# A change to a kernel

A Trainium2 kernel in Tile. Each change is traced through the code before it is run; then its result is given, and at the end why.

## The inputs

From the reference program:

~~~python
kernel_name = 'mk_adaln_ffn_d1_seqx_r4_cd39a7'
~~~

The reference program's inputs, by name, type and shape:

~~~text
x: float32 [64, 64, 512]
itok_B_1_198: int32 [64]
L0_cond_weights: float32 [200, 64, 64]
L0_ffn_w_up: float32 [1024, 512]
L0_ffn_w_down: float32 [512, 1024]
~~~

## The kernel

This version passes the check below.

~~~python
from contextlib import ExitStack
import concourse.bass as bass
import concourse.tile as tile
from concourse import mybir
from concourse.masks import make_identity
from concourse._compat import with_exitstack
F32 = mybir.dt.float32
BF16 = mybir.dt.bfloat16
I32 = mybir.dt.int32
AF = mybir.ActivationFunctionType
ALU = mybir.AluOpType
AX = mybir.AxisListType
PSUM = bass.MemoryType.PSUM
F16 = mybir.dt.float16
P = 128
EPS = 1e-5
QB = 127.0
HALF = 1536.0
MAGIC = 12582912.0 + 0x6600
@with_exitstack
def adaln_ffn_kernel(
    ctx: ExitStack,
    tc: tile.TileContext,
    x: bass.AP,
    cond: bass.AP,
    cw: bass.AP,
    w_up: bass.AP,
    w_down: bass.AP,
    had: bass.AP,
    out: bass.AP,
):
    nc = tc.nc
    B, C, T = x.shape
    D = cw.shape[2]
    FF = w_up.shape[0]
    assert C == D == 64 and w_up.shape[1] == T
    NJ = T // P
    NF = FF // P
    NS = B * C // P
    SPG = 4
    TOK = SPG * P
    assert NJ == 4 and NF == 8 and NS % SPG == 0
    c1 = float(T) ** -0.5
    c2 = float(FF) ** -0.5
    xv = x.rearrange("(s b) c t -> s (b c) t", b=2)
    xcv = x.rearrange("(s b) c (a t) -> s (c a) b t", b=2, a=2)
    ov = out.rearrange("(s b) c t -> s (b c) t", b=2)
    cwv = cw.rearrange("s c d -> (s c) d")
    const = ctx.enter_context(tc.tile_pool(name="const", bufs=1))
    xcpool = ctx.enter_context(tc.tile_pool(name="xcpool", bufs=6))
    xrpool = ctx.enter_context(tc.tile_pool(name="xrpool", bufs=4))
    wpool = ctx.enter_context(tc.tile_pool(name="wpool", bufs=6))
    work = ctx.enter_context(tc.tile_pool(name="work", bufs=3))
    small = ctx.enter_context(tc.tile_pool(name="small", bufs=4))
    tokpool = ctx.enter_context(tc.tile_pool(name="tokpool", bufs=16))
    gpool = ctx.enter_context(tc.tile_pool(name="gpool", bufs=2))
    ps = ctx.enter_context(tc.tile_pool(name="ps", bufs=4, space=PSUM))
    pst = ctx.enter_context(tc.tile_pool(name="pst", bufs=2, space=PSUM))
    psz = ctx.enter_context(tc.tile_pool(name="psz", bufs=1, space=PSUM))
    hm = const.tile([P, P], F32, tag="hm")
    ident = const.tile([P, P], F16, tag="ident")
    ones = const.tile([P, P], F32, tag="ones")
    nc.vector.memset(ones, 1.0)
    cnd = const.tile([P, B], I32, tag="cnd")
    nc.sync.dma_start(cnd, cond.rearrange("(o n) -> o n", o=1).broadcast_to([P, B]))
    part_i = const.tile([P, 1], I32, tag="part_i")
    nc.gpsimd.iota(part_i, pattern=[[0, 1]], base=0, channel_multiplier=1)
    a_i = const.tile([P, 1], I32, tag="a_i")
    nc.vector.tensor_scalar(a_i, part_i, 1, None, ALU.bitwise_and)
    row_i = const.tile([P, 1], I32, tag="row_i")
    nc.vector.tensor_scalar(row_i, part_i, 1, None, ALU.logical_shift_right)
    row_f = const.tile([P, 1], F32, tag="row_f")
    nc.vector.tensor_copy(row_f, row_i)
    idx = const.tile([P, B], I32, tag="idx")
    nc.vector.tensor_scalar(idx, cnd, float(C), row_f, ALU.mult, ALU.add)
    sgn = const.tile([P, 1], F32, tag="sgn")
    nc.vector.tensor_scalar(sgn, a_i, -2.0, 1.0, ALU.mult, ALU.add)
    xc, xr, w2 = {}, {}, {}
    def load(s):
        xc[s] = xcpool.tile([P, 2, T // 2], F32, tag="xc", name=f"xc_{s}")
        nc.sync.dma_start(xc[s], xcv[s])
        w2[s] = wpool.tile([P, 2, P], F32, tag="w2", name=f"w2_{s}")
        for b in range(2):
            i = 2 * s + b
            nc.gpsimd.indirect_dma_start(
                out=w2[s][:, b, :D],
                out_offset=None,
                in_=cwv,
                in_offset=bass.IndirectOffsetOnAxis(ap=idx[:, i : i + 1], axis=0),
            )
    def load_residual(s):
        xr[s] = xrpool.tile([P, T], F32, tag="xr", name=f"xr_{s}")
        nc.sync.dma_start(xr[s], xv[s])
    wuT = const.tile([P, NJ, FF], BF16, tag="wuT")
    wdT = const.tile([P, NF, T], BF16, tag="wdT")
    CH = 4
    wraw = {}
    def load_weight(name, w):
        n, k = w.shape
        wraw[name] = gpool.tile([P, n // P, k], F32, tag="ga", name=f"raw_{name}")
        wv = w.rearrange("(a p) k -> p a k", p=P)
        na = n // P // CH
        for i in range(CH):
            sl = slice(i * na, (i + 1) * na)
            nc.sync.dma_start(wraw[name][:, sl], wv[:, sl])
    def weight_quant(name, wT):
        raw = wraw[name]
        na, k = raw.shape[1] // CH, raw.shape[2]
        part = small.tile([P, CH], F32, tag="part", name=f"part_{name}")
        for i in range(CH):
            nc.vector.tensor_reduce(
                part[:, i : i + 1],
                raw[:, i * na : (i + 1) * na].rearrange("p a k -> p (a k)"),
                AX.X,
                ALU.add,
                apply_absolute_value=True,
            )
        tot = ps.tile([P, 512], F32, tag="ps", name=f"tot_{name}")
        nc.tensor.matmul(tot[:, :CH], ones, part, start=True, stop=True)
        mean = small.tile([P, 1], F32, tag="mean", name=f"mean_{name}")
        nc.vector.tensor_reduce(mean, tot[:, :CH], AX.X, ALU.add)
        scale = const.tile([P, 1], F32, tag=f"scale_{name}", name=f"scale_{name}")
        nc.vector.tensor_scalar(scale, mean, 1.0 / (CH * na * P * k), EPS, ALU.mult, ALU.max)
        inv = small.tile([P, 1], F32, tag="inv", name=f"inv_{name}")
        nc.vector.reciprocal(inv, scale)
        for i in range(CH):
            sl = raw[:, i * na : (i + 1) * na]
            r = work.tile([P, na, k], F32, tag="wr", name=f"wr_{name}_{i}")
            nc.vector.tensor_scalar(r, sl, inv, MAGIC, ALU.mult, ALU.add)
            t = work.tile([P, na, k], F32, tag="wt", name=f"wt_{name}_{i}")
            nc.vector.tensor_scalar(t, r, MAGIC + 1.0, MAGIC - 1.0, ALU.min, ALU.max)
            tv = halves(t.rearrange("p a k -> p (a k)"))
            for a in range(na):
                pt = pst.tile([P, NF, P], F16, tag="pst", name=f"pt_{name}_{i}_{a}")
                for c in range(k // P):
                    o = a * k + c * P
                    nc.tensor.transpose(pt[:, c, :], tv[:, o : o + P], ident)
                f = i * na + a
                unhalf(wT[:, :, f * P : (f + 1) * P], pt[:, : k // P, :])
        return scale
    xb, yT, r1, qT = {}, {}, {}, {}
    tt, e2, kd = {}, {}, {}
    ga, g2, r2, q2T, osc = {}, {}, {}, {}, {}
    def halves(r):
        return r.bitcast(F16).rearrange("p (n h) -> p n h", h=2)[:, :, 0]
    def unhalf(dst, src):
        nc.scalar.activation(dst, src, AF.Copy, bias=-HALF)
    def butterfly(engine, dst, src):
        engine.tensor_tensor(dst[0], src[0], src[1], ALU.add)
        engine.tensor_tensor(dst[1], src[0], src[1], ALU.subtract)
    def prepare(s):
        xb[s] = work.tile([P, 2, 2, P], F32, tag="xb", name=f"xb_{s}")
        v = xc[s].rearrange("p b (j q) -> p b j q", j=2)
        butterfly(nc.gpsimd, [xb[s][:, :, i] for i in range(2)], [v[:, :, i] for i in range(2)])
        nc.gpsimd.tensor_scalar(w2[s][:, :, D:], w2[s][:, :, :D], sgn, 1.0, ALU.mult, ALU.mult)
    def condition(s):
        py = ps.tile([P, 2, 2, 2, D], F32, tag="ps", name=f"py_{s}")
        for b in range(2):
            for j in range(2):
                nc.tensor.matmul(
                    py[:, b, j].rearrange("p a d -> p (a d)"),
                    xb[s][:, b, j, :],
                    w2[s][:, b, :],
                    start=True,
                    stop=True,
                )
        yT[s] = work.tile([P, 4, 2, D], F32, tag="yT", name=f"yT_{s}")
        nc.scalar.copy(
            yT[s].rearrange("p c b d -> p b c d"), py.rearrange("p b j a d -> p b (j a) d")
        )
    def quantize(pz, n, qs, name):
        r = work.tile([P, n], F32, tag=f"r{n}", name=f"r_{name}")
        nc.scalar.activation(r, pz, AF.Copy, bias=MAGIC, scale=qs)
        return r
    def transform1(s):
        pz = ps.tile([P, T], F32, tag="ps", name=f"pz_{s}")
        for c in range(NJ):
            a, j = divmod(c, 2)
            nc.tensor.matmul(
                pz[:, c * P : (c + 1) * P],
                yT[s][:, j * 2 + a].rearrange("p b d -> p (b d)"),
                hm,
                start=True,
                stop=True,
            )
        am = small.tile([P, 1], F32, tag="am1", name=f"am1_{s}")
        nc.vector.tensor_reduce(am, pz, AX.X, ALU.max, apply_absolute_value=True)
        tt[s] = small.tile([P, 1], F32, tag="tt", name=f"tt_{s}")
        nc.vector.tensor_scalar(tt[s], am, 1.0 / QB, EPS / (QB * c1), ALU.mult, ALU.max)
        qs = small.tile([P, 1], F32, tag="qs1", name=f"qs1_{s}")
        nc.vector.reciprocal(qs, tt[s])
        r1[s] = quantize(pz, T, qs, f"1_{s}")
        e2[s] = tokpool.tile([P, 1], F32, tag="e2", name=f"e2_{s}")
        nc.gpsimd.tensor_scalar(e2[s], qs, qs, ke, ALU.mult, ALU.mult)
        kd[s] = tokpool.tile([P, 1], F32, tag="kd", name=f"kd_{s}")
        nc.gpsimd.tensor_scalar(kd[s], tt[s], tt[s], kc, ALU.mult, ALU.mult)
    def transpose1(s):
        g, p = divmod(s, SPG)
        if p == 0:
            qT[g] = gpool.tile([P, NJ, TOK], BF16, tag="qT", name=f"qT_{g}")
        pt = pst.tile([P, NF, P], F16, tag="pst", name=f"pt1_{s}")
        rv = halves(r1[s])
        for j in range(NJ):
            nc.tensor.transpose(pt[:, j, :], rv[:, j * P : (j + 1) * P], ident)
        unhalf(qT[g][:, :, p * P : (p + 1) * P], pt[:, :NJ, :])
    gf = {}
    def up(g, f):
        ph = ps.tile([P, TOK], F32, tag="ps", name=f"ph_{g}_{f}")
        for j in range(NJ):
            nc.tensor.matmul(
                ph, wuT[:, j, f * P : (f + 1) * P], qT[g][:, j, :], start=(j == 0), stop=(j == NJ - 1)
            )
        nc.scalar.activation(ph, ph, AF.Relu)
        gf[f] = work.tile([P, TOK], F32, tag="gf", bufs=4, name=f"gf_{g}_{f}")
        nc.scalar.activation(gf[f], ph, AF.Square)
    def mix_pair(g, f):
        if f == 0:
            ga[g] = gpool.tile([P, NF, TOK], F32, tag="ga", name=f"ga_{g}")
        h = NF // 2
        butterfly(nc.vector, [ga[g][:, f], ga[g][:, f + h]], [gf[f], gf[f + h]])
    def mix(s):
        g, p = divmod(s, SPG)
        v = ga[g][:, :, p * P : (p + 1) * P].rearrange("p (a b c) q -> p a b c q", a=2, b=2)
        gb = work.tile([P, NF, P], F32, tag="gb", name=f"gb_{s}")
        vb = gb.rearrange("p (a b c) q -> p a b c q", a=2, b=2)
        butterfly(nc.vector, [vb[:, :, i] for i in range(2)], [v[:, :, i] for i in range(2)])
        g2[s] = work.tile([P, NF, P], F32, tag="g2", name=f"g2_{s}")
        vb = gb.rearrange("p (a c) q -> p a c q", c=2)
        v2 = g2[s].rearrange("p (a c) q -> p a c q", c=2)
        butterfly(nc.vector, [v2[:, :, i] for i in range(2)], [vb[:, :, i] for i in range(2)])
    def transform2(s):
        pz = psz.tile([P, NF, P], F32, tag="psz", name=f"pz2_{s}")
        for f in range(NF):
            nc.tensor.matmul(pz[:, f, :], g2[s][:, f, :], hm, start=True, stop=True)
        pz = pz.rearrange("p f q -> p (f q)")
        am = small.tile([P, 1], F32, tag="am2", name=f"am2_{s}")
        nc.vector.tensor_reduce(am, pz, AX.X, ALU.max, apply_absolute_value=True)
        t2 = small.tile([P, 1], F32, tag="t2", name=f"t2_{s}")
        nc.vector.tensor_scalar(t2, am, 1.0 / QB, e2[s], ALU.mult, ALU.max)
        qs = small.tile([P, 1], F32, tag="qs2", name=f"qs2_{s}")
        nc.vector.reciprocal(qs, t2)
        r2[s] = quantize(pz, FF, qs, f"2_{s}")
        osc[s] = small.tile([P, 1], F32, tag="osc", name=f"osc_{s}")
        nc.gpsimd.tensor_scalar(osc[s], t2, kd[s], sd, ALU.mult, ALU.mult)
    def transpose2(s):
        pt = pst.tile([P, NF, P], F16, tag="pst", name=f"pt2_{s}")
        rv = halves(r2[s])
        for f in range(NF):
            nc.tensor.transpose(pt[:, f, :], rv[:, f * P : (f + 1) * P], ident)
        q2T[s] = work.tile([P, NF, P], BF16, tag="q2T", name=f"q2T_{s}")
        unhalf(q2T[s], pt)
    def down(s):
        po = ps.tile([P, T], F32, tag="ps", name=f"po_{s}")
        for f in range(NF):
            nc.tensor.matmul(po, q2T[s][:, f, :], wdT[:, f, :], start=(f == 0), stop=(f == NF - 1))
        ot = work.tile([P, T], F32, tag="ot", name=f"ot_{s}")
        nc.vector.scalar_tensor_tensor(ot, po, osc[s], xr[s], ALU.mult, ALU.add)
        nc.sync.dma_start(ov[s], ot)
    HEAD = SPG
    LOADS = 4
    load(0)
    nc.sync.dma_start(hm, had)
    make_identity(nc, ident)
    load(1)
    load_weight("up", w_up)
    for s in range(2, HEAD + LOADS):
        load(s)
    load_weight("down", w_down)
    su = weight_quant("up", wuT)
    ku = const.tile([P, 1], F32, tag="ku")
    nc.vector.tensor_scalar(ku, su, c1 * c2**0.5, None, ALU.mult)
    kc = const.tile([P, 1], F32, tag="kc")
    nc.vector.tensor_scalar(kc, ku, ku, None, ALU.mult)
    ke = const.tile([P, 1], F32, tag="ke")
    nc.vector.reciprocal(ke, kc)
    nc.vector.tensor_scalar(ke, ke, EPS / QB, None, ALU.mult)
    for s in range(HEAD):
        prepare(s)
        condition(s)
        transform1(s)
        transpose1(s)
    prepare(HEAD)
    condition(HEAD)
    sd = weight_quant("down", wdT)
    def valid(s):
        return 0 <= s < NS
    for k in range(NS + SPG + 3):
        g, p = divmod(k, SPG)
        ld, ah, mx, tr, dn = k + HEAD + LOADS, k + HEAD, k - SPG, k - SPG - 1, k - SPG - 2
        if valid(ld):
            load(ld)
        if valid(mx):
            load_residual(mx)
        if valid(tr):
            transform2(tr)
        if valid(ah):
            transform1(ah)
        if valid(ah + 1):
            prepare(ah + 1)
        if valid(k):
            up(g, p)
        if valid(dn):
            down(dn)
        if valid(tr):
            transpose2(tr)
        if valid(ah):
            transpose1(ah)
        if valid(ah + 1):
            condition(ah + 1)
        if valid(k):
            up(g, p + NF // 2)
            mix_pair(g, p)
        if valid(mx):
            mix(mx)
_INS = ["x", "itok_B_1_198", "L0_cond_weights", "L0_ffn_w_up", "L0_ffn_w_down"]
def kernel(**inputs):
    import numpy as np
    import concourse.bacc as bacc
    from concourse.bass_utils import run_bass_kernel_spmd
    had = np.ones((1, 1), np.float32)
    while had.shape[0] < P:
        had = np.block([[had, had], [had, -had]])
    nc = bacc.Bacc("TRN2", target_bir_lowering=False, num_devices=1)
    arrays = {f"in_{n}": np.ascontiguousarray(inputs[n]) for n in _INS}
    arrays["had"] = np.ascontiguousarray(had)
    args = [
        nc.dram_tensor(n, a.shape, mybir.dt.from_np(a.dtype), kind="ExternalInput").ap()
        for n, a in arrays.items()
    ]
    x = arrays["in_x"]
    args.append(nc.dram_tensor("out", x.shape, mybir.dt.from_np(x.dtype), kind="ExternalOutput").ap())
    with tile.TileContext(nc) as tc:
        adaln_ffn_kernel(tc, *args)
    r = run_bass_kernel_spmd(nc, [arrays], core_ids=[0])
    return r.results[0]["out"]
~~~

## The check

Each version is built for the chip and then run in the instruction-level simulator with its race detector on. The run must end, and the outputs must be finite and agree with the reference within bounds. A version can fail by a data race, a semaphore race, a deadlock, NaN or inf, wrong values, a read of memory that it has not written, or a refusal by the build. The simulator fills memory that was never written with NaN and refuses most reads of bytes that still belong to an earlier tile. Tile gives a tile its slot at its first write; tiles of one tag take their slots in the order in which the code first writes them, while other ready work may be reordered; a deadlock over slots is found when the kernel is built. The race detector takes semaphore waits and drains, with what follows from them, as order. Queue order serves between TensorE's matmuls and transposes, except in the row-tile case below; on another engine it does not order a compute instruction's write after an earlier compute instruction's read, whatever the distance. It also counts as data races, when nothing orders them, two engines on one PSUM bank and 32-partition quadrant, reads included; two matmuls from different row tiles of one tiling mode into one bank and quadrant; and two Pool instructions in which different Q7 cores both read or both write the same 16 partitions, the cores being counted from each operand's start partition. A wait on an engine's compute instruction covers its earlier compute instructions. Most reads of SBUF or PSUM bytes last written under another tensor's name are refused, padding included.

## Change 1, to the kernel above

~~~diff
--- before.py
+++ after.py
@@ -103,48 +103,56 @@
         for i in range(CH):
             sl = slice(i * na, (i + 1) * na)
             nc.sync.dma_start(wraw[name][:, sl], wv[:, sl])
-    def weight_quant(name, wT):
+    part, inv, wt = {}, {}, {}
+    def weight_sum(name, i):
         raw = wraw[name]
-        na, k = raw.shape[1] // CH, raw.shape[2]
-        part = small.tile([P, CH], F32, tag="part", name=f"part_{name}")
-        for i in range(CH):
-            nc.vector.tensor_reduce(
-                part[:, i : i + 1],
-                raw[:, i * na : (i + 1) * na].rearrange("p a k -> p (a k)"),
-                AX.X,
-                ALU.add,
-                apply_absolute_value=True,
-            )
+        na = raw.shape[1] // CH
+        if i == 0:
+            part[name] = small.tile([P, CH], F32, tag="part", name=f"part_{name}")
+        nc.vector.tensor_reduce(
+            part[name][:, i : i + 1],
+            raw[:, i * na : (i + 1) * na].rearrange("p a k -> p (a k)"),
+            AX.X,
+            ALU.add,
+            apply_absolute_value=True,
+        )
+    def weight_scale(name):
+        n = wraw[name].shape[1] * wraw[name].shape[2] * P
         tot = ps.tile([P, 512], F32, tag="ps", name=f"tot_{name}")
-        nc.tensor.matmul(tot[:, :CH], ones, part, start=True, stop=True)
+        nc.tensor.matmul(tot[:, :CH], ones, part[name], start=True, stop=True)
         mean = small.tile([P, 1], F32, tag="mean", name=f"mean_{name}")
         nc.vector.tensor_reduce(mean, tot[:, :CH], AX.X, ALU.add)
         scale = const.tile([P, 1], F32, tag=f"scale_{name}", name=f"scale_{name}")
-        nc.vector.tensor_scalar(scale, mean, 1.0 / (CH * na * P * k), EPS, ALU.mult, ALU.max)
-        inv = small.tile([P, 1], F32, tag="inv", name=f"inv_{name}")
-        nc.vector.reciprocal(inv, scale)
-        for i in range(CH):
-            sl = raw[:, i * na : (i + 1) * na]
-            r = work.tile([P, na, k], F32, tag="wr", name=f"wr_{name}_{i}")
-            nc.vector.tensor_scalar(r, sl, inv, MAGIC, ALU.mult, ALU.add)
-            t = work.tile([P, na, k], F32, tag="wt", name=f"wt_{name}_{i}")
-            nc.vector.tensor_scalar(t, r, MAGIC + 1.0, MAGIC - 1.0, ALU.min, ALU.max)
-            tv = halves(t.rearrange("p a k -> p (a k)"))
-            for a in range(na):
-                pt = pst.tile([P, NF, P], F16, tag="pst", name=f"pt_{name}_{i}_{a}")
-                for c in range(k // P):
-                    o = a * k + c * P
-                    nc.tensor.transpose(pt[:, c, :], tv[:, o : o + P], ident)
-                f = i * na + a
-                unhalf(wT[:, :, f * P : (f + 1) * P], pt[:, : k // P, :])
+        nc.vector.tensor_scalar(scale, mean, 1.0 / n, EPS, ALU.mult, ALU.max)
+        inv[name] = const.tile([P, 1], F32, tag=f"inv_{name}", name=f"inv_{name}")
+        nc.vector.reciprocal(inv[name], scale)
         return scale
-    xb, yT, r1, qT = {}, {}, {}, {}
-    tt, e2, kd = {}, {}, {}
-    ga, g2, r2, q2T, osc = {}, {}, {}, {}, {}
+    def weight_round(name, i):
+        raw = wraw[name]
+        na, k = raw.shape[1] // CH, raw.shape[2]
+        sl = raw[:, i * na : (i + 1) * na]
+        r = work.tile([P, na, k], F32, tag="wr", bufs=2, name=f"wr_{name}_{i}")
+        nc.vector.tensor_scalar(r, sl, inv[name], MAGIC, ALU.mult, ALU.add)
+        wt[name, i] = work.tile([P, na, k], F32, tag="wt", bufs=2, name=f"wt_{name}_{i}")
+        nc.vector.tensor_scalar(wt[name, i], r, MAGIC + 1.0, MAGIC - 1.0, ALU.min, ALU.max)
+    def weight_transpose(name, wT, i):
+        na, k = wraw[name].shape[1] // CH, wraw[name].shape[2]
+        tv = halves(wt[name, i].rearrange("p a k -> p (a k)"))
+        for a in range(na):
+            pt = pst.tile([P, NF, P], F16, tag="pst", name=f"pt_{name}_{i}_{a}")
+            for c in range(k // P):
+                o = a * k + c * P
+                nc.tensor.transpose(pt[:, c, :], tv[:, o : o + P], ident)
+            f = i * na + a
+            unhalf(wT[:, :, f * P : (f + 1) * P], pt[:, : k // P, :])
     def halves(r):
         return r.bitcast(F16).rearrange("p (n h) -> p n h", h=2)[:, :, 0]
     def unhalf(dst, src):
         nc.scalar.activation(dst, src, AF.Copy, bias=-HALF)
+    xb, py, yT, pz1, qs1, r1, pt1, qT = {}, {}, {}, {}, {}, {}, {}, {}
+    tt, e2, kd = {}, {}, {}
+    ph, gf, ga, gb, g2 = {}, {}, {}, {}, {}
+    pz2, qs2, t2, r2, pt2, q2T, osc, po = {}, {}, {}, {}, {}, {}, {}, {}
     def butterfly(engine, dst, src):
         engine.tensor_tensor(dst[0], src[0], src[1], ALU.add)
         engine.tensor_tensor(dst[1], src[0], src[1], ALU.subtract)
@@ -153,111 +161,129 @@
         v = xc[s].rearrange("p b (j q) -> p b j q", j=2)
         butterfly(nc.gpsimd, [xb[s][:, :, i] for i in range(2)], [v[:, :, i] for i in range(2)])
         nc.gpsimd.tensor_scalar(w2[s][:, :, D:], w2[s][:, :, :D], sgn, 1.0, ALU.mult, ALU.mult)
-    def condition(s):
-        py = ps.tile([P, 2, 2, 2, D], F32, tag="ps", name=f"py_{s}")
+    def cond_pe(s):
+        py[s] = ps.tile([P, 2, 2, 2, D], F32, tag="ps", name=f"py_{s}")
         for b in range(2):
             for j in range(2):
                 nc.tensor.matmul(
-                    py[:, b, j].rearrange("p a d -> p (a d)"),
+                    py[s][:, b, j].rearrange("p a d -> p (a d)"),
                     xb[s][:, b, j, :],
                     w2[s][:, b, :],
                     start=True,
                     stop=True,
                 )
+    def cond_act(s):
         yT[s] = work.tile([P, 4, 2, D], F32, tag="yT", name=f"yT_{s}")
         nc.scalar.copy(
-            yT[s].rearrange("p c b d -> p b c d"), py.rearrange("p b j a d -> p b (j a) d")
+            yT[s].rearrange("p c b d -> p b c d"), py[s].rearrange("p b j a d -> p b (j a) d")
         )
     def quantize(pz, n, qs, name):
         r = work.tile([P, n], F32, tag=f"r{n}", name=f"r_{name}")
         nc.scalar.activation(r, pz, AF.Copy, bias=MAGIC, scale=qs)
         return r
-    def transform1(s):
-        pz = ps.tile([P, T], F32, tag="ps", name=f"pz_{s}")
+    def h1_pe(s):
+        pz1[s] = ps.tile([P, T], F32, tag="ps", name=f"pz_{s}")
         for c in range(NJ):
             a, j = divmod(c, 2)
             nc.tensor.matmul(
-                pz[:, c * P : (c + 1) * P],
+                pz1[s][:, c * P : (c + 1) * P],
                 yT[s][:, j * 2 + a].rearrange("p b d -> p (b d)"),
                 hm,
                 start=True,
                 stop=True,
             )
+    def h1_dve(s):
         am = small.tile([P, 1], F32, tag="am1", name=f"am1_{s}")
-        nc.vector.tensor_reduce(am, pz, AX.X, ALU.max, apply_absolute_value=True)
+        nc.vector.tensor_reduce(am, pz1[s], AX.X, ALU.max, apply_absolute_value=True)
         tt[s] = small.tile([P, 1], F32, tag="tt", name=f"tt_{s}")
         nc.vector.tensor_scalar(tt[s], am, 1.0 / QB, EPS / (QB * c1), ALU.mult, ALU.max)
-        qs = small.tile([P, 1], F32, tag="qs1", name=f"qs1_{s}")
-        nc.vector.reciprocal(qs, tt[s])
-        r1[s] = quantize(pz, T, qs, f"1_{s}")
+        qs1[s] = small.tile([P, 1], F32, tag="qs1", name=f"qs1_{s}")
+        nc.vector.reciprocal(qs1[s], tt[s])
+    def h1_act(s):
+        r1[s] = quantize(pz1[s], T, qs1[s], f"1_{s}")
+    def h1_pool(s):
         e2[s] = tokpool.tile([P, 1], F32, tag="e2", name=f"e2_{s}")
-        nc.gpsimd.tensor_scalar(e2[s], qs, qs, ke, ALU.mult, ALU.mult)
+        nc.gpsimd.tensor_scalar(e2[s], qs1[s], qs1[s], ke, ALU.mult, ALU.mult)
         kd[s] = tokpool.tile([P, 1], F32, tag="kd", name=f"kd_{s}")
         nc.gpsimd.tensor_scalar(kd[s], tt[s], tt[s], kc, ALU.mult, ALU.mult)
-    def transpose1(s):
+    def t1_pe(s):
+        pt1[s] = pst.tile([P, NF, P], F16, tag="pst", name=f"pt1_{s}")
+        rv = halves(r1[s])
+        for j in range(NJ):
+            nc.tensor.transpose(pt1[s][:, j, :], rv[:, j * P : (j + 1) * P], ident)
+    def t1_act(s):
         g, p = divmod(s, SPG)
         if p == 0:
             qT[g] = gpool.tile([P, NJ, TOK], BF16, tag="qT", name=f"qT_{g}")
-        pt = pst.tile([P, NF, P], F16, tag="pst", name=f"pt1_{s}")
-        rv = halves(r1[s])
-        for j in range(NJ):
-            nc.tensor.transpose(pt[:, j, :], rv[:, j * P : (j + 1) * P], ident)
-        unhalf(qT[g][:, :, p * P : (p + 1) * P], pt[:, :NJ, :])
-    gf = {}
-    def up(g, f):
-        ph = ps.tile([P, TOK], F32, tag="ps", name=f"ph_{g}_{f}")
+        unhalf(qT[g][:, :, p * P : (p + 1) * P], pt1[s][:, :NJ, :])
+    def up_pe(g, f):
+        ph[f] = ps.tile([P, TOK], F32, tag="ps", name=f"ph_{g}_{f}")
         for j in range(NJ):
             nc.tensor.matmul(
-                ph, wuT[:, j, f * P : (f + 1) * P], qT[g][:, j, :], start=(j == 0), stop=(j == NJ - 1)
+                ph[f],
+                wuT[:, j, f * P : (f + 1) * P],
+                qT[g][:, j, :],
+                start=(j == 0),
+                stop=(j == NJ - 1),
             )
-        nc.scalar.activation(ph, ph, AF.Relu)
-        gf[f] = work.tile([P, TOK], F32, tag="gf", bufs=4, name=f"gf_{g}_{f}")
-        nc.scalar.activation(gf[f], ph, AF.Square)
-    def mix_pair(g, f):
+    def up_act(g, f):
+        nc.scalar.activation(ph[f], ph[f], AF.Relu)
+        gf[f] = work.tile([P, TOK], F32, tag="gf", bufs=6, name=f"gf_{g}_{f}")
+        nc.scalar.activation(gf[f], ph[f], AF.Square)
+    def mix_a(g, f):
         if f == 0:
             ga[g] = gpool.tile([P, NF, TOK], F32, tag="ga", name=f"ga_{g}")
         h = NF // 2
         butterfly(nc.vector, [ga[g][:, f], ga[g][:, f + h]], [gf[f], gf[f + h]])
-    def mix(s):
+    def mix_b(s):
         g, p = divmod(s, SPG)
         v = ga[g][:, :, p * P : (p + 1) * P].rearrange("p (a b c) q -> p a b c q", a=2, b=2)
-        gb = work.tile([P, NF, P], F32, tag="gb", name=f"gb_{s}")
-        vb = gb.rearrange("p (a b c) q -> p a b c q", a=2, b=2)
+        gb[s] = work.tile([P, NF, P], F32, tag="gb", name=f"gb_{s}")
+        vb = gb[s].rearrange("p (a b c) q -> p a b c q", a=2, b=2)
         butterfly(nc.vector, [vb[:, :, i] for i in range(2)], [v[:, :, i] for i in range(2)])
+    def mix_c(s):
         g2[s] = work.tile([P, NF, P], F32, tag="g2", name=f"g2_{s}")
-        vb = gb.rearrange("p (a c) q -> p a c q", c=2)
+        vb = gb[s].rearrange("p (a c) q -> p a c q", c=2)
         v2 = g2[s].rearrange("p (a c) q -> p a c q", c=2)
         butterfly(nc.vector, [v2[:, :, i] for i in range(2)], [vb[:, :, i] for i in range(2)])
-    def transform2(s):
-        pz = psz.tile([P, NF, P], F32, tag="psz", name=f"pz2_{s}")
+    def h2_pe(s):
+        pz2[s] = psz.tile([P, NF, P], F32, tag="psz", name=f"pz2_{s}")
         for f in range(NF):
-            nc.tensor.matmul(pz[:, f, :], g2[s][:, f, :], hm, start=True, stop=True)
-        pz = pz.rearrange("p f q -> p (f q)")
+            nc.tensor.matmul(pz2[s][:, f, :], g2[s][:, f, :], hm, start=True, stop=True)
+    def h2_dve(s):
         am = small.tile([P, 1], F32, tag="am2", name=f"am2_{s}")
-        nc.vector.tensor_reduce(am, pz, AX.X, ALU.max, apply_absolute_value=True)
-        t2 = small.tile([P, 1], F32, tag="t2", name=f"t2_{s}")
-        nc.vector.tensor_scalar(t2, am, 1.0 / QB, e2[s], ALU.mult, ALU.max)
-        qs = small.tile([P, 1], F32, tag="qs2", name=f"qs2_{s}")
-        nc.vector.reciprocal(qs, t2)
-        r2[s] = quantize(pz, FF, qs, f"2_{s}")
+        flat = pz2[s].rearrange("p f q -> p (f q)")
+        nc.vector.tensor_reduce(am, flat, AX.X, ALU.max, apply_absolute_value=True)
+        t2[s] = small.tile([P, 1], F32, tag="t2", name=f"t2_{s}")
+        nc.vector.tensor_scalar(t2[s], am, 1.0 / QB, e2[s], ALU.mult, ALU.max)
+        qs2[s] = small.tile([P, 1], F32, tag="qs2", name=f"qs2_{s}")
+        nc.vector.reciprocal(qs2[s], t2[s])
+    def h2_act(s):
+        r2[s] = quantize(pz2[s].rearrange("p f q -> p (f q)"), FF, qs2[s], f"2_{s}")
+    def h2_pool(s):
         osc[s] = small.tile([P, 1], F32, tag="osc", name=f"osc_{s}")
-        nc.gpsimd.tensor_scalar(osc[s], t2, kd[s], sd, ALU.mult, ALU.mult)
-    def transpose2(s):
-        pt = pst.tile([P, NF, P], F16, tag="pst", name=f"pt2_{s}")
+        nc.gpsimd.tensor_scalar(osc[s], t2[s], kd[s], sd[0], ALU.mult, ALU.mult)
+    def t2_pe(s):
+        pt2[s] = pst.tile([P, NF, P], F16, tag="pst", name=f"pt2_{s}")
         rv = halves(r2[s])
         for f in range(NF):
-            nc.tensor.transpose(pt[:, f, :], rv[:, f * P : (f + 1) * P], ident)
+            nc.tensor.transpose(pt2[s][:, f, :], rv[:, f * P : (f + 1) * P], ident)
+    def t2_act(s):
         q2T[s] = work.tile([P, NF, P], BF16, tag="q2T", name=f"q2T_{s}")
-        unhalf(q2T[s], pt)
-    def down(s):
-        po = ps.tile([P, T], F32, tag="ps", name=f"po_{s}")
+        unhalf(q2T[s], pt2[s])
+    def down_pe(s):
+        po[s] = ps.tile([P, T], F32, tag="ps", name=f"po_{s}")
         for f in range(NF):
-            nc.tensor.matmul(po, q2T[s][:, f, :], wdT[:, f, :], start=(f == 0), stop=(f == NF - 1))
+            nc.tensor.matmul(
+                po[s], q2T[s][:, f, :], wdT[:, f, :], start=(f == 0), stop=(f == NF - 1)
+            )
+    def down_dve(s):
         ot = work.tile([P, T], F32, tag="ot", name=f"ot_{s}")
-        nc.vector.scalar_tensor_tensor(ot, po, osc[s], xr[s], ALU.mult, ALU.add)
+        nc.vector.scalar_tensor_tensor(ot, po[s], osc[s], xr[s], ALU.mult, ALU.add)
         nc.sync.dma_start(ov[s], ot)
     HEAD = SPG
     LOADS = 4
+    sd = []
     load(0)
     nc.sync.dma_start(hm, had)
     make_identity(nc, ident)
@@ -266,7 +292,24 @@
     for s in range(2, HEAD + LOADS):
         load(s)
     load_weight("down", w_down)
-    su = weight_quant("up", wuT)
+    ctx.enter_context(tc.manual_schedule())
+    def head(s):
+        cond_pe(s)
+        cond_act(s)
+        h1_pe(s)
+        h1_dve(s)
+        h1_act(s)
+        t1_pe(s)
+        t1_act(s)
+        if s + 3 <= HEAD + 1:
+            prepare(s + 3)
+    for s in range(3):
+        prepare(s)
+    for i in range(CH - 1):
+        weight_sum("up", i)
+    head(0)
+    weight_sum("up", CH - 1)
+    su = weight_scale("up")
     ku = const.tile([P, 1], F32, tag="ku")
     nc.vector.tensor_scalar(ku, su, c1 * c2**0.5, None, ALU.mult)
     kc = const.tile([P, 1], F32, tag="kc")
@@ -274,44 +317,69 @@
     ke = const.tile([P, 1], F32, tag="ke")
     nc.vector.reciprocal(ke, kc)
     nc.vector.tensor_scalar(ke, ke, EPS / QB, None, ALU.mult)
+    for i in range(CH):
+        weight_round("up", i)
+        if i + 1 < HEAD:
+            head(i + 1)
+        weight_transpose("up", wuT, i)
     for s in range(HEAD):
-        prepare(s)
-        condition(s)
-        transform1(s)
-        transpose1(s)
-    prepare(HEAD)
-    condition(HEAD)
-    sd = weight_quant("down", wdT)
+        h1_pool(s)
+    cond_pe(HEAD)
+    cond_act(HEAD)
     def valid(s):
         return 0 <= s < NS
-    for k in range(NS + SPG + 3):
+    for k in range(NS + SPG + 4):
         g, p = divmod(k, SPG)
-        ld, ah, mx, tr, dn = k + HEAD + LOADS, k + HEAD, k - SPG, k - SPG - 1, k - SPG - 2
-        if valid(ld):
-            load(ld)
+        ah, mx, tr, dn = k + HEAD, k - SPG, k - SPG - 2, k - SPG - 3
+        if valid(k + HEAD + LOADS):
+            load(k + HEAD + LOADS)
+        if valid(tr):
+            load_residual(tr)
+            h2_pe(tr)
+            h2_dve(tr)
+            h2_pool(tr)
+        if valid(ah):
+            h1_pe(ah)
+            h1_dve(ah)
+            h1_pool(ah)
+        if valid(k):
+            up_pe(g, p)
+        if valid(ah + 2):
+            prepare(ah + 2)
+        if valid(tr):
+            h2_act(tr)
+        if valid(ah):
+            h1_act(ah)
+        if valid(k):
+            up_act(g, p)
+        if valid(k - 1):
+            mix_a(*divmod(k - 1, SPG))
+        if valid(dn):
+            down_pe(dn)
+            down_dve(dn)
+        if k < CH:
+            weight_sum("down", k)
+        if k == CH - 1:
+            sd.append(weight_scale("down"))
+        if CH <= k < CH + 2:
+            for i in range(2 * (k - CH), 2 * (k - CH) + 2):
+                weight_round("down", i)
+                weight_transpose("down", wdT, i)
+        if valid(tr):
+            t2_pe(tr)
+            t2_act(tr)
+        if valid(ah):
+            t1_pe(ah)
+            t1_act(ah)
         if valid(mx):
-            load_residual(mx)
-        if valid(tr):
-            transform2(tr)
-        if valid(ah):
-            transform1(ah)
+            mix_b(mx)
+            mix_c(mx)
         if valid(ah + 1):
-            prepare(ah + 1)
+            cond_pe(ah + 1)
+            cond_act(ah + 1)
         if valid(k):
-            up(g, p)
-        if valid(dn):
-            down(dn)
-        if valid(tr):
-            transpose2(tr)
-        if valid(ah):
-            transpose1(ah)
-        if valid(ah + 1):
-            condition(ah + 1)
-        if valid(k):
-            up(g, p + NF // 2)
-            mix_pair(g, p)
-        if valid(mx):
-            mix(mx)
+            up_pe(g, p + NF // 2)
+            up_act(g, p + NF // 2)
 _INS = ["x", "itok_B_1_198", "L0_cond_weights", "L0_ffn_w_up", "L0_ffn_w_down"]
 def kernel(**inputs):
     import numpy as np
~~~

### Trace

1. Hunks in order.
   - `weight_quant` is split into `weight_sum`, `weight_scale`, `weight_round` and `weight_transpose`. Tags touched: `part`, `ps`, `inv_*` (now const), `wr` and `wt` with `bufs=2`, `pst`. It reads `wraw` (tag `ga`, gpool).
   - The stages are split into `_pe`, `_dve`, `_act` and `_pool` functions. PSUM tiles are kept in dicts; `gf` goes from 4 to 6 buffers; `sd` becomes a list.
   - `ctx.enter_context(tc.manual_schedule())` is entered after the loads.
   - The head is interleaved: `prepare` runs up to three ahead, and `h1_pool` is deferred for s=0..3.
   - The main loop is reordered: `tr = k-6`, `dn = k-7`, `mix_a` for k-1, and the down weights are spread over k=0..5.

2. PSUM room. `ps` has 4 slots of 2048 B, so 4 banks. `pst` holds 8*128*2 = 2048 B in 2 slots, so 2 banks. `psz` holds 8*128*4 = 4096 B, so 2 banks. The total is 8, unchanged.
   First writes on `ps` in one trip are `pz1`, `ph[p]`, `po`, perhaps `tot`, `py`, `ph[p+4]`. At k=3 (`dn`=-4) they are pz_7, ph_0_3, tot_down, py_8, ph_0_7. The readers `h1_act` and `up_act` precede `cond_pe`, and the fifth tile takes pz_7's slot, already read. Each `pst` tile is followed at once by its `unhalf`. `psz` is read by `h2_dve` and `h2_act` before the next trip's `h2_pe`. No cycle here.

3. Do the deferred `h1_pool` calls exhaust `tt` and `qs1`, with 4 slots each? The head writes s=0..3, exactly four tiles, then `for s in range(HEAD): h1_pool(s)` reads them before `h1_dve(4)` at k=0 needs a fifth. `ke` and `kc` are written before that loop. `e2_s` is written at k=s-4 and read at k=s+6, about 11 live of 16. This closes.

4. `xb` has 3 slots. `prepare(0..2)` fill them; `prepare(3)` follows `cond_pe(0)`, `prepare(4)` follows `cond_pe(1)`, and `prepare(5)` follows `cond_pe(2)`. At k=0 `prepare(6)` takes xb_3's slot, read by `cond_pe(3)`. At k=1 `prepare(7)` takes xb_4's, whose reader stood before the loop. Closed.

5. `gf` with dict keys reused: at k=4, `up_act(1,0)` replaces `gf[0]`, then `mix_a(0,3)` reads `gf[3]` and `gf[7]`, both written at k=3. At most three tiles are live of six. `ph[f]` is consumed in the trip that writes it.
   `g2_s` is written at k=s+4 and read at k=s+6 before g2_{s+2+1}: at k=6 `h2_pe(0)` reads g2_0 and then `mix_c(2)` writes the third slot. Closed.

6. `qT`: qT_1 is first written by `t1_act(4)` at k=0 in the second slot. qT_2 is first written at k=4, and needs qT_0, last read by `up_pe(0,7)` at k=3. Closed.
   wdT is complete at k=5, before `down_pe(0)` at k=7; `sd[0]` is appended at k=3, before `h2_pool(0)` at k=6. Both close.

7. Space. `work` per partition: wr 8, wt 8, xb 6, yT 6, r512 6, r1024 12, gf 12, gb 12, g2 12, q2T 6, ot 6, giving 94 KiB. gpool is 32+8, and const about 18, xc 12, xr 8, w2 6. That is about 178 KiB against the roughly 208 KiB the Trainium skill's SBUF page gives as usable. Far from the limit.

8. Operands: `h1_pool` and `h2_pool` run on GpSimd with SBUF tiles only, no PSUM. `inv` in const has distinct tags. Each stage reads bytes written under the same tile name. Nothing illegal is found.

9. Tag `ga`, 2 slots shared by raw_up, raw_down, ga_0, ga_1 and so on. Each is 16 KiB. First writes in code order: raw_up slot 0, raw_down slot 1, then ga_0 by `mix_a(0,0)` at k=1. raw_up's last reader is `weight_round("up", 3)` before the loop, so ga_0 gets slot 0.
   ga_1 is first written by `mix_a(1,0)`, at k=5 through `mix_a(*divmod(k - 1, SPG))`. Which slot is free then?
   - Slot 0, ga_0: read by `mix_b(s)` with `mx = k - SPG`, so s=0 at k=4, s=1 at k=5, s=2 at k=6, s=3 at k=7. At k=5 the reads for s=1,2,3 stand later in the code than `mix_a`.
   - Slot 1, raw_down: `CH <= k < CH + 2` gives `range(2 * (k - CH), 2 * (k - CH) + 2)`, so i=0,1 at k=4 and i=2,3 at k=5. In trip k=5 that block stands after `mix_a`. Chunks 2 and 3 are still to be read by `weight_round` when `mix_a(1,0)` is issued.
   So neither slot is free.

10. Could other work go ahead and free slot 1? `mix_a` and `weight_round` are both on `nc.vector`. In a freely scheduled kernel `weight_round("down", 2)` could overtake, since its inputs are ready. Here the whole loop lies inside `tc.manual_schedule()`, whose name and the hand-split stages say the order per engine is the written one. Then VectorE waits at `mix_a(1,0)` for the release of raw_down, and that release needs `weight_round("down", 2)` and `(…, 3)` behind it on the same in-order queue. Slot 0 needs `mix_b(1)`, also behind. The wait is circular.
    Does k=5 occur with `valid(4)`? `load(7)` runs without a guard, so NS is at least 8. It occurs. In the old code the down weights were rounded before the loop, so raw_down was free when ga_1 came at k=4.

11. A second place: `xcpool` and `wpool` have 6 slots, while loads 0..7 precede the manual region. w2_6 on the Pool queue needs w2_0 released by `cond_pe(0)`, which needs Pool's `prepare(0)`. Were those loads held in front of the region, this too would be a cycle; outside it they may be delayed, and the printed lines do not decide. Later, `load(8)` needs w2_2, read in the head, which is fine.

12. Weighing. PSUM, the small tags, space and operands close. The `ga` tag at k=5 does not close under written order: its slot cycle depends on no timing, and is found when slots are assigned at build. The only escape would be a manual region that still reorders VectorE. The forecast is a deadlock over slots.

Verdict before the run: it deadlocks (chance of passing: 7 in 100).

### Result

The version deadlocked.

~~~text
DeadlockException: Deadlock detected!
Tile ga_1_824 (needed by I-825, InstTensorTensor from kernel.py::157) is waiting for a slot of tag 'ga' of pool 'gpool' (bufs=2); all of that tag's slots are held by ga_0_533, raw_down_190.
If the tiles on a line above must be live at the same time, raise bufs= for their tag or give some of them another tag.
  line 400, in kernel: with tile.TileContext(nc) as tc:
~~~

## Trying a fix

Steps 9 and 10 found this fault: ga_1_824 is the tile written by `mix_a(1,0)` at k=5, while ga_0_533 and raw_down_190 hold both `ga` slots. A repair must put `weight_round("down", 2)` and `("down", 3)` ahead of that write on VectorE.

~~~diff
--- before.py
+++ after.py
@@ -353,6 +353,4 @@
         if valid(k):
             up_act(g, p)
-        if valid(k - 1):
-            mix_a(*divmod(k - 1, SPG))
         if valid(dn):
             down_pe(dn)
@@ -366,4 +364,6 @@
                 weight_round("down", i)
                 weight_transpose("down", wdT, i)
+        if valid(k - 1):
+            mix_a(*divmod(k - 1, SPG))
         if valid(tr):
             t2_pe(tr)
~~~

At k=5 both remaining rounds now precede ga_1, so raw_down's slot is free. ga_2 comes at k=9, after ga_0's last reader at k=7. `mix_a(0,3)` still precedes `mix_b(0)` at k=4, and `gf` still holds at most three live tiles before it. No tile grows and the transposes wait on nothing behind `mix_a`. The remaining risk is a later fault that this early build failure hid. Chance of passing: 88 in 100.

The patched version passed the check.

The run confirms that the build closes and the outputs agree; it does not prove step 11's question about loads 6 and 7 in general, and the patched version was not run on a chip. The patch cures the fault. It gives up `mix_a`'s place ahead of the down rounds, at k=4 too, where only k=5 needed it. It also puts `mix_a` behind `weight_sum` at k=1 to 3, behind `weight_scale` at k=3, and behind `down_dve` in each trip that has one. The try's "must" is too strong: as the message says, a third `ga` buffer or another tag for some of the tiles also addresses the slot shortage, at the price of SBUF room. "ga_2 comes at k=9" holds only if `valid(8)`; with x of shape [64, 64, 512], NS is 64 * 64 / 128 = 32, so it does.

## Why change 1 failed

The deciding rule is that a tile takes its slot at its first write, and tiles of one tag are first written in code order. It comes from the check's statement. With VectorE kept in written order, which is likely from the name `tc.manual_schedule()` and the result, the last read of one old tile has to stand before that write. Before the change `weight_quant("down", wdT)` stood ahead of the loop, so `raw_down` was fully read before it.

On a chip. The build stops while the instructions are being ordered, so no program exists and nothing reaches a chip.

The trace in hindsight. The forecast was right, and for the reported cause. Step 9 decided it and holds.

Step 10 rested on a guess, that `tc.manual_schedule()` keeps VectorE in written order. Both runs agree with it: moving `mix_a` behind the rounds was enough. Step 11 left open whether loads 6 and 7, issued ahead of six-slot pools, form a cycle. The patched version keeps those lines and passes, so there they do no harm.

To carry over. When one-time work is spread over the trips of a manually ordered loop and its buffer shares a tag with loop tiles, find the trip where each new tile of that tag is first written. Check that for some slot the last read of the old tile waits on nothing that stands behind that write in an engine's order. Where that read and the write are on one engine, the read has to stand first.
